# Window attention, residual convolution, convolution-cell grid and final convolution over eight images

A Trainium2 kernel in raw Bass, and a series of changes to it. Each change is traced through the code, then its result is given.

The kernel takes eight images through normalised window attention with a residual, a residual convolution, a 4 by 4 grid of convolution cells and a last convolution. Each `body(m)` walks a list of cells; every output of a cell is two units, and PE accumulates a unit in two of the four banks of `conv_ps` while ACT, helped by DVE for shared cells, adds the bias, applies the ReLU and stores into the row tiles `P` or the half tiles `S`. SP then copies neighbour rows into the halo partitions of those tiles, and Pool does the power step of the norms. Attention and the first convolution of later images run as side steps between the units. Semaphores order everything: `conv_done` and `relu_done` count units, `vec_relu_done` counts DVE's share, and the halo semaphores count DMAs.

## The inputs

The reference program's inputs, by name, type and shape:

~~~text
x: float32 [8, 16, 112, 112]
L0_conv_w_qkv: float32 [48, 16]
L0_conv_w_proj: float32 [16, 16]
L0_conv_b_proj: float32 [16]
L0_conv_rel_pos_h: float32 [7, 1]
L0_conv_rel_pos_w: float32 [7, 1]
L1_conv_weight: float32 [16, 144]
L2_conv_W: float32 [4, 4, 48, 48, 3, 3]
L2_conv_b: float32 [4, 4, 48]
L3_conv_weight_int8: float32 [16, 16, 3, 3]
L3_conv_scale_weight: float32 [16]
L3_conv_bias: float32 [16]
~~~

## The kernel

This version passes the check below. Parts that the changes do not touch are left out, as marked.

~~~python
import numpy as np
import concourse.bass as bass
from concourse import mybir
from contextlib import ExitStack
FP32 = mybir.dt.float32
BF16 = mybir.dt.bfloat16
ALU = mybir.AluOpType
ACT = mybir.ActivationFunctionType
AX = mybir.AxisListType
B, CH, H, W = 8, 16, 112, 112
PW = 4
WPX = PW * PW
BLK = 8
BROWS = H // 4
XW = W // 2
BP = BLK * CH
WROWS = BROWS // PW
CHUNK = PW * XW
NWIN = XW // PW
SUBS = 2
SW = NWIN // SUBS
NSUB = WROWS * SUBS
G = H // 2
HG = G // 2
XP = W + 2
EPS = 1e-5
COLS, ROWS = 4, 4
RIGHT, UP, DOWN = 0, 1, 2
NQ = 4
QG = G // NQ
QX = W // NQ
QN = QG * QX
def cell_outs(col, row):
    if col == COLS - 1:
        return [RIGHT] if row == ROWS - 1 else [DOWN]
    return {0: [DOWN, RIGHT], ROWS - 1: [UP, RIGHT]}.get(row, [DOWN, UP, RIGHT])
def has_pair(col, row):
    return col > 0
def has_single(col, row):
    return col == 0 or 0 < row < ROWS - 1
CELLS = [(c, r) for c in range(COLS) for r in range(ROWS)]
LAST = (COLS - 1, ROWS - 1)
HALF_OF = {(0, 0): 1, (0, 1): 0, (0, 2): 1, (1, 0): 2, (1, 1): 0, (2, 0): 1, (2, 1): 0, (3, 0): 1, (3, 1): 0}
INPUT = ("input", 2)
def out_place(col, row, out):
    if out == RIGHT:
        return ("pair", row, 0)
    if out == UP:
        return ("pair", row - 1, 1)
    return ("half", HALF_OF[col, row]) if (col, row) in HALF_OF else ("pair", 3, 1)
def in_places(col, row):
    if col == 0:
        return [INPUT if row == 0 else out_place(0, row - 1, DOWN)]
    got = [("pair", row, 0), ("pair", row, 1)]
    return got + ([out_place(col, row - 1, DOWN)] if has_single(col, row) else [])
def single_place(col, row):
    return in_places(col, row)[-1]
def strips_of(col, row, u):
    return (u, u + 2) if has_single(col, row) else (2 * u, 2 * u + 1)
BODY = [((3, 0), 1), ((2, 2), 1), ((3, 1), 1), ((2, 3), 1), ((0, 0), 0), ((3, 2), 1), ((0, 1), 0), ((3, 3), 1),
        ((0, 2), 0), ((1, 0), 0), ((0, 3), 0), ((1, 1), 0), ((1, 2), 0), ((2, 0), 0), ((1, 3), 0), ((2, 1), 0)]
EARLY_BODY = [x for x in BODY if not x[1]]
LATE_BODY = [x for x in BODY if x[1]]
def units_of(body):
    return [(cell, o, u) for cell, late in body for o in cell_outs(*cell) for u in range(2)]
UNITS_F, UNITS, UNITS_L = units_of(EARLY_BODY), units_of(BODY), units_of(LATE_BODY)
NF, NB, NL = len(UNITS_F), len(UNITS), len(UNITS_L)
NS = NF + (B - 1) * NB + NL
def body_of(m):
    return (EARLY_BODY if m < 0 else LATE_BODY if m == B - 1 else BODY) if isinstance(m, int) else BODY
def units_in(m):
    return units_of(body_of(m))
def unit_base(m):
    return 0 if isinstance(m, int) and m < 0 else m * NB + NF
def n_dmas(key):
    return 2 if key[0] == "pair" else 6
def count_halos():
    n = {}
    need = {}
    def wrote(m, what, key):
        n[key] = n.get(key, 0) + n_dmas(key)
        need[m, what] = [(key, n[key])]
    for m in range(-1, B):
        if m < B - 1:
            wrote(m, "conv1", INPUT)
            wrote(m, "input", INPUT)
        for (cell, late) in body_of(m):
            need[m, cell] = [(key, n[key]) for key in in_places(*cell)]
            for o in cell_outs(*cell) if cell != LAST else []:
                wrote(m, (cell, o), out_place(*cell, o))
# ... lines 91 to 93 left out
HALOS = count_halos()
def halo_values(m, what):
    if isinstance(m, int):
        return [(key, 16 * v) for key, v in HALOS[m, what]]
    got = []
    for (key, v), (_, v1) in zip(HALOS[0, what], HALOS[1, what]):
        for j in range(B - 2):
            assert (key, v + j * (v1 - v)) in HALOS[j, what]
        got.append((key, m * (16 * (v1 - v)) + 16 * v))
    return got
PE_FIRST = {0: [("qkv", 0, 0), ("conv1", 0, 0), ("conv1", 1, 0), ("mean2", 0, 0), ("var2", 0, 0), ("qkv", 1, 0)],
# ... lines 105 to 110 left out
PE_MID = {2: [("qkv", 1, 0)], 7: [("proj", 0, 0), ("qkv", 2, 0)], 12: [("proj", 1, 0), ("qkv", 3, 0)],
# ... lines 112 to 115 left out
PE_BEFORE = {2: [("qkv", 1, 0)], 7: [("proj", 0, 0), ("qkv", 2, 0)], 12: [("proj", 1, 0), ("qkv", 3, 0)],
# ... lines 117 to 120 left out
ACT_FIRST = {0: [("qkv", 0, 0), ("exp", 0, 0), ("qkv", 1, 0), ("exp", 1, 0)], 3: [("exp", 2, 0)],
# ... lines 122 to 125 left out
ACT_MID = {2: [("qkv", 1, 0), ("exp", 1, 0)], 5: [("exp", 2, 0)], 7: [("qkv", 2, 0), ("exp", 3, 0)],
# ... lines 127 to 130 left out
ACT_BEFORE = {2: [("qkv", 1, 0), ("exp", 1, 0)], 5: [("exp", 2, 0)], 7: [("qkv", 2, 0), ("exp", 3, 0)],
# ... lines 132 to 134 left out
SP_FIRST = {1: [("xb", 1), ("input", 0)], 30: [("xa", 2)], 44: [("conv1", 1)], 47: [("xb", 2)],
            49: [("input", 1)]}
SP_MID = {35: [("x3", -1)], 48: [("xa", 2)], 63: [("conv1", 1)], 66: [("xb", 2)], 67: [("input", 1)]}
SP_BEFORE = {35: [("x3", -1)], 62: [("conv1", 1)], 67: [("input", 1)]}
SP_LATE = {35: [("x3", -1)]}
SP_LAST = {NL - 4: [("last", 0)]}
SHARED_FIRST, SHARED_MID, SHARED_LATE, SHARED_LAST = [], [(0, 0), (0, 1), (0, 2), (0, 3)], [(0, 0), (0, 1), (0, 2), (0, 3)], [(3, 0), (2, 2), (3, 1), (2, 3), (3, 2)]
def shared_in(m):
    return {-1: SHARED_FIRST, B - 2: SHARED_LATE, B - 1: SHARED_LAST}.get(m, SHARED_MID) if isinstance(m, int) else SHARED_MID
def n_shared(m, end):
    return sum(cell in shared_in(m) for cell, _, _ in units_in(m)[:end])
def vec_value(m, k):
    ahead, per = n_shared(-1, NF), sum(cell in SHARED_MID for cell, _, _ in UNITS)
    if not isinstance(m, int):
        return m * per + ahead + n_shared(m, k + 1)
    if m < 0:
        return n_shared(m, k + 1)
    return ahead + min(m, B - 2) * per + (n_shared(B - 2, NB) if m == B - 1 else 0) + n_shared(m, k + 1)
def sides(m, first, mid, before, late={}, last={}):
    return {-1: first, B - 3: before, B - 2: late, B - 1: last}.get(m, mid) if isinstance(m, int) else mid
# ... lines 155 to 161 left out
W_ALL = _n
def conv_block(nc, x, wqkv, wproj, bproj, rel_bias, w1, wc, bc, w3, sw3, b3, g_all, ident, out):
    ctx = ExitStack()
    with ctx:
        def sb(name, shape, dt=FP32):
            return ctx.enter_context(nc.sbuf_tensor(name, shape, dt))
        def sem(name):
            return ctx.enter_context(nc.semaphore(name))
        x3_dram = nc.dram_tensor("x3_scratch", [B, 128, QG * W], FP32, kind="Internal").ap()
        prm_dram = nc.dram_tensor("prm_scratch", [2, B * 2 * CH], FP32, kind="Internal").ap()
        amax_dram = nc.dram_tensor("amax_scratch", [128], FP32, kind="Internal").ap()
        P = [sb(f"pair{r}", [128, G, XP]) for r in range(ROWS)]
        S = [sb(f"half{k}", [128, HG, XP]) for k in range(3)]
# ... lines 175 to 185 left out
        XA = sb("x_block", [BP, BROWS * XW])
        XB = sb("stream0", [128, QG, W])
        QKV = sb("qkv", [BP, 2, 3, CHUNK])
        E = sb("scores", [BP, 2, SW, WPX * WPX])
# ... lines 190 to 211 left out
        conv_ps = ctx.enter_context(nc.psum_tensor("conv_banks", [128, 4, 512], FP32))
        side_ps = ctx.enter_context(nc.psum_tensor("side_banks", [128, 3, 512], FP32))
        stat_ps = ctx.enter_context(nc.psum_tensor("stat_bank", [128, 512], FP32))
        relw = E[:, 0, 0, :]
        def stat(k):
            return stat_ps[:, CHUNK + 16 * k:CHUNK + 16 * (k + 1)]
        proj_ps = stat_ps[:, 0:CHUNK]
        E_LEN = SW * WPX * WPX
# ... lines 220 to 223 left out
        def row_max(m):
            return m[:].unsqueeze(2).to_broadcast([BP, SW * WPX, WPX])
        def first_sum(kind, j):
            return conv_ps[0:BP, 2 * (kind == "num") + j % 2, 0:SW * WPX]
        flat = [t[:].rearrange("p g x -> p (g x)") for t in (*P, *S)]
        XF = [flat[t][:, 0:G * W] for t in range(2)]
        VF = flat[2]
        Q = [flat[3].bitcast(BF16)[:, t * G * XP:(t + 1) * G * XP].rearrange("p (g x) -> p g x", g=G)
             for t in range(2)]
        QH = [flat[4 + t].bitcast(BF16).rearrange("p (g x) -> p g x", g=G) for t in range(2)]
        w3f = w_all[:, 0:6 * 128]
        w3b = w_all[:, 6 * 128:9 * 128].bitcast(BF16)
        amaxF = w_all[:, 9 * 128:10 * 128]
        consts_in = sem("consts_in")
        zeroed = sem("zeroed")
        half_set = sem("half_set")
        relb_ready = sem("relb_ready")
        x_in = sem("x_in")
        xb_in = sem("xb_in")
        w_in = sem("w_in")
        conv_done = sem("conv_done")
        relu_done = sem("relu_done")
        vec_relu_done = sem("vec_relu_done")
        added = sem("added")
        finished = sem("finished")
        conv1_done = sem("conv1_done")
        added1 = sem("added1")
        moved = sem("moved")
        side_chain = sem("side_chain")
        conv1_chain = sem("conv1_chain")
        main_chain = sem("main_chain")
        held = sem("held")
        sp_held = sem("sp_held")
        pe_held = sem("pe_held")
        norm_sems = [{n: sem(f"{n}{k}") for n in ("meanvar_ready", "mean_done", "spread_ready",
                                                  "var_done", "base_ready", "rstd_done", "norm_ready")}
                     for k in range(4)]
        xn_ready = sem("xn_ready")
        qkv_done = sem("qkv_done")
        qkv_ready = sem("qkv_ready")
        scores_ready = sem("scores_ready")
        exp_done = sem("exp_done")
        att_ready = sem("att_ready")
        first_chain = sem("first_chain")
        first_max_ready = sem("first_max_ready")
        first_den_done = sem("first_den_done")
        first_weighted = sem("first_weighted")
        first_num_done = sem("first_num_done")
        proj_done = sem("proj_done")
        x1_ready = sem("x1_ready")
        c_ready = sem("c_ready")
        x3_stored = sem("x3_stored")
        halo = {("pair", r, g): sem(f"halo_{r}_{g}") for r in range(ROWS) for g in range(2)}
        halo[INPUT] = sem("halo_input")
        halo |= {("half", k): sem(f"halo_half{k}") for k in range(3)}
        amax_ready = sem("amax_ready")
# ... lines 280 to 287 left out
        scales_ready = sem("scales_ready")
        v_ready = sem("v_ready")
        q_ready = sem("q_ready")
        q_halo = [[sem(f"q_halo{t}{h}") for h in range(2)] for t in range(2)]
        conv3_done = sem("conv3_done")
        scaled = sem("scaled")
        summed = sem("summed")
        out_stored = sem("out_stored")
        def wait_halos(eng, m, what, kinds=("pair", "half", "input")):
            for key, value in halo_values(m, what):
                if key[0] in kinds:
                    eng.wait_ge(halo[key], value)
        def unit_banks(k):
            return 2 * (k % 2)
        def unit_operands(k, cell, o, u, quarters):
            n = unit_banks(k)
            bias = 3 * CELLS.index(cell) + o
            key = out_place(*cell, o)
            far = has_single(*cell)
            for q in quarters:
                at = slice(32 * q, 32 * q + 32)
                cols = slice(1 + QX * q, 1 + QX * (q + 1))
                b_ap = b_cell[at, bias:bias + 1]
                if key[0] == "half" and far:
                    for h in range(2):
                        yield (S[key[1]][64 * h:64 * h + 32, QG * u:QG * (u + 1), cols],
                               conv_ps[at, n + h, 0:QN].rearrange("p (g j) -> p g j", j=QX), b_ap)
                    continue
                if key[0] == "half":
                    dst = S[key[1]][64 * u:64 * u + 32, :, cols].rearrange("p (b g) j -> p b g j", b=2)
                else:
                    own = P[key[1]][32 * key[2]:32 * key[2] + 32, :, cols]
                    if far:
                        dst = own.rearrange("p (b g) j -> p b g j", b=2)[:, :, QG * u:QG * (u + 1), :]
                    else:
                        dst = own[:, HG * u:HG * (u + 1), :].rearrange("p (b g) j -> p b g j", b=2)
                yield dst, conv_ps[at, n:n + 2, 0:QN].rearrange("p b (g j) -> p b g j", j=QX), b_ap
        def send_half(eng, key):
            T, s = S[key[1]], halo[key]
            for at in (0, 64):
                eng.dma_start(T[at + 32:at + 48, 1:HG], T[at + 16:at + 32, 0:HG - 1]).then_inc(s, 16)
                eng.dma_start(T[at + 48:at + 64, 0:HG - 1], T[at:at + 16, 1:HG]).then_inc(s, 16)
            eng.dma_start(T[96:112, 0], T[16:32, HG - 1]).then_inc(s, 16)
            eng.dma_start(T[48:64, HG - 1], T[64:80, 0]).then_inc(s, 16)
        block = ctx.enter_context(nc.Block())
        @block.sync
        def _(sp):
            def load_x(i):
                if not (isinstance(i, int) and i == 0):
                    sp.wait_ge(xn_ready, i * WROWS)
                for h in range(2):
                    for g in range(NQ):
                        at = 64 * h + 16 * g
                        sp.dma_start(XA[at:at + 16].rearrange("p (y w) -> p y w", w=XW),
                                     x[i][:, BROWS * g:BROWS * (g + 1), XW * h:XW * (h + 1)]).then_inc(x_in, 16)
            def load_xb(i):
                if not (isinstance(i, int) and i == 0):
                    sp.wait_ge(added1, i * NQ)
                for q in range(NQ):
                    for r in range(2):
                        at = 32 * q + 16 * r
                        sp.dma_start(XB[at:at + 16], x[i].rearrange("c (q g r) w -> q r c g w", q=NQ, r=2)[q, r]
                                     ).then_inc(xb_in, 16)
            def send_pair(key):
                T, own, s = P[key[1]], 32 * key[2], halo[key]
                at = 64 + own
                sp.dma_start(T[at:at + 16, 1:G], T[own + 16:own + 32, 0:G - 1]).then_inc(s, 16)
                sp.dma_start(T[at + 16:at + 32, 0:G - 1], T[own:own + 16, 1:G]).then_inc(s, 16)
            def send_input(i, which):
                sp.wait_ge(c_ready, i * 2 * NQ + (which + 1) * NQ)
                send_half(sp, INPUT)
            def side_step(m, kind, d):
                i = m + 1 + d
                if kind == "xb":
                    load_xb(i)
                elif kind == "xa":
                    load_x(i)
                elif kind == "conv1":
                    send_input(i, 0)
                elif kind == "input":
                    send_input(i, 1)
                elif kind == "x3":
                    store_x3(i)
                elif kind == "last":
                    sp.wait_ge(conv_done, NS - 4)
                    sp.sem_inc(sp_held, 1)
                    sp.wait_ge(x3_stored, (B - 1) * 16)
                    load_last(0, 0, 4)
                    load_last(1, 4, B - 1)
            def store_x3(i):
                sp.wait_ge(finished, i + 1)
                sp.dma_start(x3_dram[i], X2[:].rearrange("p g w -> p (g w)")).then_inc(x3_stored, 16)
            def load_last(t, first, end):
                for i in range(first, end):
                    o = 32 * (i % 4)
                    sp.dma_start(XF[t][o:o + 32].rearrange("p (q n) -> p q n", q=NQ),
                                 x3_dram[i].rearrange("(q p) n -> p q n", q=NQ)).then_inc(xf_in[t], 16)
            def body(m):
                for k, (cell, o, u) in enumerate(units_in(m)):
                    for kind, d in sides(m, SP_FIRST, SP_MID, SP_BEFORE, SP_LATE, SP_LAST).get(k, []):
                        side_step(m, kind, d)
                    if u == 1 and cell != LAST:
                        sp.wait_ge(relu_done, unit_base(m) + k + 1)
                        if cell in shared_in(m):
                            sp.sem_inc(sp_held, 1)
                            sp.wait_ge(vec_relu_done, vec_value(m, k))
                        key = out_place(*cell, o)
                        send_half(sp, key) if key[0] == "half" else send_pair(key)
            load_x(0)
            for dst, src in ((ga[:], g_all), (wq_sb[:], wqkv), (relb[:], rel_bias[0].partition_broadcast(BP)),
                             (relw, rel_bias[1].partition_broadcast(BP)), (wp_sb[:], wproj),
                             (bp_sb[:], bproj), (w_c1[:], w1), (b_cell[:], bc),
                             (swF[:, 0:1], sw3), (swF[:, 1:2], b3), (eye, ident)):
                sp.dma_start(dst, src).then_inc(consts_in, 16)
            sp.dma_start(w_all[:], wc).then_inc(w_in, 16)
            load_xb(0)
            load_x(1)
# ... lines 405 to 411 left out
            body(B - 1)
            sp.wait_ge(conv_done, NS)
            sp.dma_start(w3f, w3).then_inc(w3_in, 16)
            store_x3(B - 1)
# ... lines 416 to 428 left out
            for t in range(2):
                for h in range(2):
                    sp.wait_ge(q_ready, t * NQ + (HG // 14 + 1 if h == 0 else NQ))
                    lo, hi = h * HG, (h + 1) * HG
                    top, bot = max(lo, 1), min(hi, G - 1)
# ... lines 434 to 453 left out
            def clear(ap, counted, n):
                if n:
                    pool.wait_ge(counted, n)
                pool.memset(ap, 0.0).then_inc(counted, 1)
                return n + 1
            def rstd(i, k, nm, n):
                p = nm.shape[0]
                s = norm_sems[k]
                pool.wait_ge(s["base_ready"], i + 1)
                nc.gpsimd.tensor_tensor(nm[:, 2], nm[:, 1], minus_half[0:p, 0:n],
                                        ALU.pow).then_inc(s["rstd_done"], 1)
            def rstd_of(i, k):
                rstd(i, k, (nm0, nm1, nm2)[k][:].rearrange("p (k n) -> p k n", n=1), 1)
# ... lines 467 to 497 left out
        def _(act):
            def side_step(m, kind, k):
                i = m + 2
                if kind == "qkv":
                    act.wait_ge(qkv_done, i * WROWS + k + 1)
                    if isinstance(m, int) and m == -2:
                        act.wait_ge(first_weighted, SUBS * max(k - 1, 0))
                    else:
                        act.wait_ge(att_ready, i * NSUB + SUBS * max(k - 1, 0))
                    nc.scalar.activation(QKV[:, k % 2], side_ps[0:BP, :, 0:CHUNK], ACT.Copy
                                         ).then_inc(qkv_ready, 1)
                else:
                    act.wait_ge(scores_ready, i * NSUB + k + 1)
                    e = first_E[k % 4] if isinstance(m, int) and m == -2 else E[:, k % 2]
                    nc.scalar.activation(e, e, ACT.Exp).then_inc(exp_done, 1)
            def empty(m, k, cell, o, u):
                act.wait_ge(conv_done, unit_base(m) + k + (2 if cell == LAST and u == 0 else 1))
                if (cell, o, u) == ((0, 3), RIGHT, 0) and not (isinstance(m, int) and m < 0):
                    act.wait_ge(added, m + 1)
                if cell == LAST:
# ... lines 518 to 520 left out
                    src = conv_ps[:, n:n + 2, 0:QN].rearrange("p b (g j) -> p b g j", j=QX)
                    nc.scalar.activation(dst, src, ACT.Relu, bias=b_cell[:, bias:bias + 1]).then_inc(relu_done, 1)
                    return
                for dst, src, b_ap in unit_operands(k, cell, o, u, range(2 if cell in shared_in(m) else NQ)):
                    done = nc.scalar.activation(dst, src, ACT.Relu, bias=b_ap)
                done.then_inc(relu_done, 1)
            def body(m):
                for k, (cell, o, u) in enumerate(units_in(m)):
                    for kind, j, d in sides(m, ACT_FIRST, ACT_MID, ACT_BEFORE).get(k, []):
                        side_step(m + d, kind, j)
                    empty(m, k, cell, o, u)
# ... lines 532 to 558 left out
        def _(pe):
            def mean_step(i, k, mv, gmat, p, n=1):
                s = norm_sems[k]
                pe.wait_ge(s["meanvar_ready"], i + 1)
                nc.tensor.matmul(stat(k)[0:p, 0:n], gmat, mv[:, 0:n], start=True, stop=True).then_inc(s["mean_done"], 1)
            def var_step(i, k, mv, gmat, p, n=1):
                s = norm_sems[k]
                pe.wait_ge(s["spread_ready"], i + 1)
                nc.tensor.matmul(stat(k)[0:p, 0:2 * n], gmat, mv[:, 0:2 * n], start=True, stop=True
                                 ).then_inc(s["var_done"], 1)
            def conv1(i, attending, half):
# ... lines 570 to 572 left out
                else:
                    pe.wait_ge(added1, i * NQ + 1)
                pe.sem_inc(pe_held, 1)
                a, b = 2 * half, 2 * half + 1
                for xs in ((a, b), (b, a)):
                    for kx in range(3):
                        for s in range(NQ):
                            at = slice(64 * (s // 2), 64 * (s // 2) + 64)
                            xq = xs[s // 2]
                            rhs = S[INPUT[1]][at, QG * (s % 2):QG * (s % 2 + 1), QX * xq + kx:QX * (xq + 1) + kx]
                            done = nc.tensor.matmul(side_ps[32 * s:32 * s + 32, xq % 3, 0:QN],
                                                    w_c1[at, 32 * kx:32 * kx + 32], rhs, start=kx == 0, stop=kx == 2)
                done.then_inc(conv1_done, 1)
            def side_step(m, kind, k):
                i = m + 2
                if kind == "mean0":
                    if not (isinstance(i, int) and i == 0):
                        pe.wait_ge(norm_sems[1]["spread_ready"], i)
                        pe.sem_inc(pe_held, 1)
                    mean_step(i, 0, mv0, ga[:], BP)
                elif kind == "var0":
                    if not (isinstance(i, int) and i == 0):
                        pe.wait_ge(norm_sems[1]["base_ready"], i)
                        pe.sem_inc(pe_held, 1)
                    var_step(i, 0, mv0, ga[:], BP)
                elif kind == "mean1":
                    mean_step(i, 1, mv1, ga[:], BP)
                elif kind == "var1":
                    var_step(i, 1, mv1, ga[:], 128)
                elif kind == "mean2":
                    mean_step(m + 1, 2, mv2, ga[:], 128)
                elif kind == "var2":
                    var_step(m + 1, 2, mv2, ga[:], 128)
                elif kind == "conv1":
                    conv1(m + 1, 0 if isinstance(m, int) and m == B - 2 else 1, k)
                elif kind == "qkv":
                    pe.wait_ge(xn_ready, i * WROWS + k + 1)
                    pe.wait_ge(qkv_ready, i * WROWS + k)
                    if k and not (isinstance(m, int) and m == -2):
                        pe.wait_ge(added1, (m + 2) * NQ)
                    rhs = att[:, k % 3, :].rearrange("p (i w j) -> p w i j", i=PW, j=PW)
                    for o in range(3):
                        done = nc.tensor.matmul(side_ps[0:BP, o, 0:CHUNK], wq_sb[:, o, :], rhs, start=True, stop=True)
                    done.then_inc(qkv_done, 1)
                else:
                    pe.wait_ge(att_ready, i * NSUB + SUBS * (k + 1))
                    if not (isinstance(i, int) and i == 0 and k == 0):
                        pe.wait_ge(x1_ready, i * WROWS + k)
                    rhs = att[:, k % 3].rearrange("p (w g r j) -> p r g w j", g=2, r=2, j=PW)
                    for h in range(2):
                        dst = proj_ps.rearrange("p (g x) -> p g x", g=2)[:, :, XW * h:XW * (h + 1)]
                        for r in range(2):
                            done = nc.tensor.matmul(dst, wp_sb[:, h, r], rhs[:, r], start=r == 0, stop=r == 1)
                    done.then_inc(proj_done, 1)
            def conv_unit(m, k, cell, o, u, first):
                row = cell[1]
                n = unit_banks(k)
                if first:
                    wait_halos(pe, m, cell, ("pair",))
                if not (isinstance(m, int) and m < 0 and k < 2):
                    pe.wait_ge(relu_done, unit_base(m) + k - 1)
                    if k >= 2 and units_in(m)[k - 2][0] in shared_in(m):
                        pe.wait_ge(vec_relu_done, vec_value(m, k - 2))
                if cell == LAST:
                    for kx in range(3):
                        w = w_all[:, W_PAIR[cell, o] + 32 * kx:W_PAIR[cell, o] + 32 * kx + 32]
                        for b in range(2):
                            at = QX * (2 * u + b) + kx
                            for s in range(NQ):
                                done = nc.tensor.matmul(conv_ps[32 * s:32 * s + 32, n + b, 0:QN], w,
                                                        P[row][:, QG * s:QG * (s + 1), at:at + QX],
                                                        start=kx == 0, stop=kx == 2)
                    return done
                strips = strips_of(*cell, u)
                single = has_single(*cell)
                for kx in range(3) if has_pair(*cell) else []:
                    w = w_all[:, W_PAIR[cell, o] + 32 * kx:W_PAIR[cell, o] + 32 * kx + 32]
                    for b, s in enumerate(strips):
                        for q in range(NQ):
                            done = nc.tensor.matmul(conv_ps[32 * q:32 * q + 32, n + b, 0:QN], w,
                                                    P[row][:, QG * s:QG * (s + 1), QX * q + kx:QX * (q + 1) + kx],
                                                    start=kx == 0, stop=kx == 2 and not single)
                if single and first:
                    wait_halos(pe, m, cell, ("half",))
                if single and (first or not has_pair(*cell)):
                    pe.sem_inc(pe_held, 1)
                T = S[single_place(*cell)[1]] if single else None
                for kx in range(3) if single else []:
                    at = W_SINGLE[cell, o] + 32 * kx
                    for q in range(NQ):
                        for h in range(2):
                            rows = slice(64 * h, 64 * h + 64)
                            done = nc.tensor.matmul(conv_ps[32 * q:32 * q + 32, n + h, 0:QN], w_all[rows, at:at + 32],
                                                    T[rows, QG * u:QG * (u + 1), QX * q + kx:QX * (q + 1) + kx],
                                                    start=kx == 0 and not has_pair(*cell), stop=kx == 2)
                return done
            def body(m):
                seen = None
                for k, (cell, o, u) in enumerate(units_in(m)):
                    for kind, j, d in sides(m, PE_FIRST, PE_MID, PE_BEFORE).get(k, []):
                        side_step(m + d, kind, j)
                    if cell == (0, 0) and cell != seen:
                        wait_halos(pe, m, "input")
                    conv_unit(m, k, cell, o, u, cell != seen).then_inc(conv_done, 1)
                    seen = cell
            pe.wait_ge(consts_in, N_CONST * 16)
            def first_sums(kind, j, done_sem):
                e = first_E[j % 4].rearrange("p w (a b) -> p (w a) b", b=WPX)
                for b in range(WPX):
                    done = nc.tensor.matmul(first_sum(kind, j), eye, e[:, :, b], start=b == 0, stop=b == WPX - 1)
                done.then_inc(done_sem, 1)
            side_step(-2, "mean0", 0)
            side_step(-2, "var0", 0)
            side_step(-2, "qkv", 0)
            def first_den(j):
                pe.wait_ge(exp_done, j + 1)
                if j >= 2:
                    pe.wait_ge(att_ready, j - 1)
                first_sums("den", j, first_den_done)
            side_step(-2, "qkv", 1)
            first_den(0)
            for j in range(NSUB):
                if j % SUBS == 1 and j > SUBS:
                    side_step(-2, "proj", (j - 3) // SUBS)
                if j % SUBS == 1 and (j + 3) // SUBS < WROWS:
# ... lines 698 to 721 left out
            pe.wait_ge(q_zeroed, N_QZERO)
            pe.wait_ge(relu_done, NS)
            for s in range(28):
                t, g = s // 14, 4 * (s % 14)
                if g % HG == 0:
                    pe.wait_ge(q_halo[t][g // HG], 8 * 16)
                if s >= 4:
                    pe.wait_ge(summed, s - 4 + 1)
                for q in range(6):
                    T, dx = (Q, QH)[q // 3][t], q % 3
                    done = nc.tensor.matmul(conv_ps[:, s % 4, 0:4 * W], w3b[:, q * 128:(q + 1) * 128],
                                            T[:, g:g + 4, dx:dx + W], start=q == 0, stop=q == 5)
                done.then_inc(conv3_done, 1)
        @block.vector
        def _(dve):
            class Chain:
                def __init__(self, s, per_image):
                    self.s, self.per, self.n, self.i = s, per_image, 0, 0
                def start(self, i):
                    self.i, self.n = i, 0
                def inc(self, ins):
                    self.n += 1
                    return ins.then_inc(self.s, 1)
                def wait(self):
                    dve.wait_ge(self.s, self.i * self.per + self.n)
                def hold(self):
                    self.wait()
                    dve.sem_inc(held, 1)
                def end(self):
                    assert self.n == self.per, self.n
# ... lines 752 to 756 left out
            def centre(i, k, ch, mv, dev, n=1):
                s = norm_sems[k]
                p = mv.shape[0]
                dve.wait_ge(s["mean_done"], i + 1)
                ch.inc(nc.vector.tensor_tensor(dev, mv[:, 0:n], stat(k)[0:p, 0:n], ALU.subtract))
                ch.wait()
                ch.inc(nc.vector.tensor_tensor(dev, dev, dev, ALU.mult))
                ch.wait()
                nc.vector.tensor_tensor(mv[:, n:2 * n], mv[:, n:2 * n], dev, ALU.add).then_inc(s["spread_ready"], 1)
# ... lines 766 to 776 left out
            def norm(i, k, ch, mv, dev, nm, n=1):
                centre(i, k, ch, mv, dev, n)
                spread(i, k, ch, nm, n)
            def block_stats(k, rows, st, mv, ch):
                for c in range(NQ):
                    ch.inc(nc.vector.bn_stats(st[:, c, :], rows[:, c * QN:(c + 1) * QN]))
                ch.hold()
                nc.vector.bn_aggr(mv[:], st[:].rearrange("p c k -> p (c k)")).then_inc(norm_sems[k]["meanvar_ready"], 1)
            def normalise_chunk(i, k):
                if k == 0:
                    dve.wait_ge(norm_sems[0]["norm_ready"], i + 1)
                    dve.sem_inc(held, 1)
                dve.wait_ge(proj_done, i * WROWS + max(k - 2, 0))
                nc.vector.tensor_scalar(att[:, k % 3], XA[:, k * CHUNK:(k + 1) * CHUNK], nm0[:, 2:3], nm0[:, 3:4],
                                        ALU.mult, ALU.add).then_inc(xn_ready, 1)
            def normalise_stream(n, nm, i, last_read=None):
                X = (XB, X1)[n - 1]
                dve.wait_ge(norm_sems[n]["norm_ready"], i + 1)
                if n == 1 and last_read is not None:
                    dve.sem_inc(held, 1)
                    dve.wait_ge(conv_done, last_read)
                for q in range(NQ):
                    at = slice(32 * q, 32 * q + 32)
                    h, lo = q // 2, QG * (q % 2)
                    nc.vector.tensor_scalar(S[INPUT[1]][64 * h:64 * h + 32, lo:lo + QG, 1:W + 1], X[at], nm[at, 2:3],
                                            nm[at, 3:4], ALU.mult, ALU.add).then_inc(c_ready, 1)
            def empty(m, cells):
                for k, (cell, o, u) in enumerate(units_in(m)):
                    if cell not in cells:
                        continue
                    dve.wait_ge(conv_done, unit_base(m) + k + 1)
                    for dst, src, b_ap in unit_operands(k, cell, o, u, range(2, NQ)):
                        done = nc.vector.tensor_scalar(dst, src, b_ap, 0.0, ALU.add, ALU.max)
                    done.then_inc(vec_relu_done, 1)
            def products(i, j, ch, e):
                k, s = divmod(j, SUBS)
# ... lines 813 to 823 left out
            def scores(i, j, ch, e, m):
                ea = e.rearrange("p w (a b) -> p (w a) b", a=WPX)
                products(i, j, ch, e)
                dve.wait_ge(scores_ready, i * NSUB + j)
                ch.inc(nc.vector.tensor_reduce(m[:], ea, AX.X, ALU.max))
                ch.wait()
                nc.vector.tensor_tensor(ea, ea, row_max(m), ALU.subtract).then_inc(scores_ready, 1)
# ... lines 831 to 847 left out
            def residual(i, k):
                dve.wait_ge(proj_done, i * WROWS + k + 1)
                if k == 0:
                    dve.sem_inc(held, 1)
                    dve.wait_ge(xb_in, (i + 1) * N_LOAD * 16)
                rows = XB[:].rearrange("p g w -> p (g w)")[:, k * CHUNK:(k + 1) * CHUNK]
                nc.vector.scalar_tensor_tensor(rows, proj_ps, bp_sb[:, 0:1], rows, ALU.add, ALU.add
                                               ).then_inc(x1_ready, 1)
            def stream_stats(ch, X, st):
                rows = X[:].rearrange("p g w -> p (g w)")
                for c in range(NQ):
                    ch.inc(nc.vector.bn_stats(st[:, c, :], rows[:, c * QN:(c + 1) * QN]))
            def first_weigh(j):
                k, s = divmod(j, SUBS)
                lo, hi = s * SW * WPX, (s + 1) * SW * WPX
                e4 = first_E[j % 4].rearrange("p w (a b) -> p w a b", a=WPX)
                v = QKV[:, k % 2, 2, lo:hi].rearrange("p (w a) -> p w a", a=WPX).unsqueeze(2).to_broadcast([BP, SW, WPX, WPX])
                dve.wait_ge(first_den_done, j + 1)
                nc.vector.tensor_tensor(e4, e4, v, ALU.mult).then_inc(first_weighted, 1)
# ... lines 867 to 912 left out
            def add_conv1(i):
                second.start(i)
                for xq in range(NQ):
                    dve.wait_ge(conv1_done, i * 2 + xq // 2 + 1)
                    cols = slice(QX * xq, QX * (xq + 1))
                    src = side_ps[:, xq % 3, 0:QN].rearrange("p (g j) -> p g j", j=QX)
                    nc.vector.tensor_tensor(X1[:, :, cols], src, XB[:, :, cols], ALU.add).then_inc(added1, 1)
                dve.wait_ge(added1, (i + 1) * NQ)
                stream_stats(second, X1, st2)
# ... lines 922 to 927 left out
            def finish(m, i):
                main_.start(i)
                dve.wait_ge(moved, i + 1)
                dve.sem_inc(held, 1)
                dve.wait_ge(relu_done, unit_base(m) + 1 + units_in(m).index((LAST, RIGHT, 1)))
                nc.vector.tensor_tensor(X2[:], P[3][:, 1:1 + QG, 1:W + 1], X2[:], ALU.add).then_inc(added, 1)
                dve.wait_ge(added, i + 1)
                stream_stats(main_, X2, st3)
                rows = X2[:].rearrange("p g w -> p (g w)")
                main_.inc(nc.vector.tensor_reduce(cur3[:, 2:3], rows, AX.X, ALU.max))
                nc.vector.tensor_reduce(cur3[:, 3:4], rows, AX.X, ALU.min).then_inc(finished, 1)
                main_.hold()
                main_.inc(nc.vector.bn_aggr(cur3[:, 0:2], st3[:].rearrange("p c k -> p (c k)")))
# ... lines 941 to 944 left out
            def move_stream(i):
                if not (isinstance(i, int) and i == 0):
                    dve.wait_ge(x3_stored, i * 16)
                nc.vector.tensor_copy(X2[:], X1[:]).then_inc(moved, 1)
            def body(m):
                early, late = isinstance(m, int) and m < 0, isinstance(m, int) and m >= B - 2
                if late:
                    if m < B - 1:
                        add_conv1(m + 1)
                        empty(m, SHARED_LATE[:-1])
                        finish(m, m)
                        empty(m, SHARED_LATE[-1:])
                        move_stream(m + 1)
                    else:
                        empty(m, SHARED_LAST)
                        finish(m, m)
                    return
                i = m + 2
                side.start(i - 1)
                scores(i, 0, side, E[:, 0], mx)
                add_conv1(m + 1)
                for j in range(NSUB):
                    if j % SUBS == 0 and j // SUBS + 1 < WROWS:
                        normalise_chunk(i, j // SUBS + 1)
                    if j + 1 < NSUB:
                        scores(i, j + 1, side, E[:, (j + 1) % 2], mx)
                    if not early and j == 7:
                        empty(m, [(0, 3)])
                    weigh(i, j)
                    if not early and j == 4:
                        empty(m, [(0, 0)])
                    if not early and j == 5:
                        empty(m, [(0, 1)])
                    if not early and j == 6:
                        empty(m, [(0, 2)])
                    if not early and j == 6:
                        finish(m, m)
                    if j == 9:
                        move_stream(m + 1)
                    if j > SUBS and j % SUBS == 1:
                        residual(i, j // SUBS - 1)
                last_read = unit_base(m) + 1 + units_in(m).index(((1, 1), RIGHT, 1))
                more = not (isinstance(m, int) and m == B - 3)
                turn(i, side, last_read, more)
                if more:
                    side.end()
# ... lines 991 to 1017 left out
            dve.wait_ge(w3_in, 16)
            dve.wait_ge(conv_done, NS)
            nc.vector.tensor_copy(w3b, w3f).then_inc(w3_ready, 1)
            dve.wait_ge(prm_in, 9 * 16)
# ... lines 1022 to 1041 left out
            for s in range(28):
                t, g = s // 14, 4 * (s % 14)
                xc = XF[t][:, g * W:(g + 4) * W]
                dve.wait_ge(scaled, s + 1)
                nc.vector.tensor_tensor(xc, conv_ps[:, s % 4, 0:4 * W], xc, ALU.add).then_inc(summed, 1)
N_CONST = 11
N_LOAD = 2 * NQ
N_ZERO = 5 * ROWS + 3 * 3
N_QZERO = 8
ROUND = 1.5 * 2.0 ** 23
SIDE_CHAIN = 2 * (NQ + 3) + NSUB * 7
CONV1_CHAIN = NQ + 3
MAIN_CHAIN = NQ + 3
def _stationary(w, out, chans, kx, kind):
    lhs = np.zeros((128, 32), w.dtype)
    for blk in range(8):
# ... lines 1058 to 1065 left out
def _arrays(a):
# ... lines 1067 to 1088 left out
    bc = np.tile(a["L2_conv_b"].reshape(len(CELLS) * 3, CH).T, (8, 1))
# ... lines 1090 to 1102 left out
    g_all = np.tile(same, (BLK, BLK)) / (2 * BLK)
    return {
        "x": x, "wqkv": wqkv, "wproj": wproj, "bproj": np.tile(a["L0_conv_b_proj"], BLK)[:, None],
        "rel_bias": rel, "w1": w1s, "wc": wc, "bc": bc, "w3": w3.reshape(128, -1),
        "sw3": np.tile(a["L3_conv_scale_weight"], 8)[:, None], "b3": np.tile(a["L3_conv_bias"], 8)[:, None],
# ... lines 1108 to 1110 left out
def kernel(**inputs):
# ... lines 1112 to 1117 left out
    args = [nc.dram_tensor(n, v.shape, mybir.dt.from_np(v.dtype), kind="ExternalInput").ap()
            for n, v in arrays.items()]
    args.append(nc.dram_tensor("out_dram", (B, CH, H, W), FP32, kind="ExternalOutput").ap())
# ... lines 1121 to 1124 left out
~~~

## The check

Each version is built for the chip and then run in the instruction-level simulator with its race detector on. The run must end, and the outputs must be finite and agree with the reference within bounds. A version can fail by a data race (a PSUM bank conflict among them), a semaphore race, a deadlock, NaN or inf, wrong values, a read of memory that it has not written, or a refusal by the build. The simulator fills memory that was never written with NaN and refuses most reads of bytes that still belong to an earlier tile.

## Change 1, to the kernel above

This one passes the check and is taken as given; a later change starts from it.

~~~diff
--- before.py
+++ after.py
@@ -255,6 +255,7 @@
         held = sem("held")
         sp_held = sem("sp_held")
         pe_held = sem("pe_held")
+        part_done = sem("part_done")
         norm_sems = [{n: sem(f"{n}{k}") for n in ("meanvar_ready", "mean_done", "spread_ready",
                                                   "var_done", "base_ready", "rstd_done", "norm_ready")}
                      for k in range(4)]
@@ -666,6 +667,33 @@
                                                     T[rows, QG * u:QG * (u + 1), QX * q + kx:QX * (q + 1) + kx],
                                                     start=kx == 0 and not has_pair(*cell), stop=kx == 2)
                 return done
+            def first_cell_units(m, k, o):
+                cell = (0, 0)
+                if not (isinstance(m, int) and m < 0 and k < 2):
+                    pe.wait_ge(relu_done, unit_base(m) + k)
+                    for j in (k - 2, k - 1):
+                        if units_in(m)[j][0] in shared_in(m):
+                            pe.wait_ge(vec_relu_done, vec_value(m, j))
+                pe.sem_inc(pe_held, 1)
+                T = S[single_place(*cell)[1]]
+                for kx in range(3):
+                    at = W_SINGLE[cell, o] + 32 * kx
+                    for phase in range(2):
+                        for part in (1, 0):
+                            u = (phase + part) % 2
+                            for q in range(NQ):
+                                for h in range(2):
+                                    rows = slice(64 * h + 32 * part, 64 * h + 32 * part + 32)
+                                    done = nc.tensor.matmul(
+                                        conv_ps[32 * q:32 * q + 32, 2 * u + h, 0:QN], w_all[rows, at:at + 32],
+                                        T[rows, QG * u:QG * (u + 1), QX * q + kx:QX * (q + 1) + kx],
+                                        start=kx == 0 and phase == 0, stop=kx == 2 and phase == 1)
+                            if kx == 2 and phase == 1:
+                                done.then_inc(conv_done, 1)
+                        if not (kx == 2 and phase == 1):
+                            done.then_inc(part_done, 1)
+                            pe.wait_ge(part_done, (m + 1) * 10 + (5 if o == RIGHT else 0) + 2 * kx + phase + 1)
+                            pe.sem_inc(pe_held, 1)
             def body(m):
                 seen = None
                 for k, (cell, o, u) in enumerate(units_in(m)):
~~~

## Change 2, to the kernel above

~~~diff
--- before.py
+++ after.py
@@ -30,6 +30,8 @@
 QG = G // NQ
 QX = W // NQ
 QN = QG * QX
+BG = HG // NQ
+BX = W // 2
 def cell_outs(col, row):
     if col == COLS - 1:
         return [RIGHT] if row == ROWS - 1 else [DOWN]
@@ -306,22 +308,24 @@
             far = has_single(*cell)
             for q in quarters:
                 at = slice(32 * q, 32 * q + 32)
-                cols = slice(1 + QX * q, 1 + QX * (q + 1))
+                top = BG * (q // 2)
+                cols = slice(1 + BX * (q % 2), 1 + BX * (q % 2 + 1))
                 b_ap = b_cell[at, bias:bias + 1]
                 if key[0] == "half" and far:
                     for h in range(2):
-                        yield (S[key[1]][64 * h:64 * h + 32, QG * u:QG * (u + 1), cols],
-                               conv_ps[at, n + h, 0:QN].rearrange("p (g j) -> p g j", j=QX), b_ap)
+                        yield (S[key[1]][64 * h:64 * h + 32, QG * u + top:QG * u + top + BG, cols],
+                               conv_ps[at, n + h, 0:QN].rearrange("p (g j) -> p g j", j=BX), b_ap)
                     continue
                 if key[0] == "half":
-                    dst = S[key[1]][64 * u:64 * u + 32, :, cols].rearrange("p (b g) j -> p b g j", b=2)
+                    dst = S[key[1]][64 * u:64 * u + 32, :, cols].rearrange("p (b g) j -> p b g j", b=2
+                                                                           )[:, :, top:top + BG]
                 else:
                     own = P[key[1]][32 * key[2]:32 * key[2] + 32, :, cols]
                     if far:
-                        dst = own.rearrange("p (b g) j -> p b g j", b=2)[:, :, QG * u:QG * (u + 1), :]
+                        dst = own.rearrange("p (b g) j -> p b g j", b=2)[:, :, QG * u + top:QG * u + top + BG]
                     else:
-                        dst = own[:, HG * u:HG * (u + 1), :].rearrange("p (b g) j -> p b g j", b=2)
-                yield dst, conv_ps[at, n:n + 2, 0:QN].rearrange("p b (g j) -> p b g j", j=QX), b_ap
+                        dst = own[:, HG * u:HG * (u + 1), :].rearrange("p (b g) j -> p b g j", b=2)[:, :, top:top + BG]
+                yield dst, conv_ps[at, n:n + 2, 0:QN].rearrange("p b (g j) -> p b g j", j=BX), b_ap
         def send_half(eng, key):
             T, s = S[key[1]], halo[key]
             for at in (0, 64):
@@ -650,7 +654,8 @@
                     for b, s in enumerate(strips):
                         for q in range(NQ):
                             done = nc.tensor.matmul(conv_ps[32 * q:32 * q + 32, n + b, 0:QN], w,
-                                                    P[row][:, QG * s:QG * (s + 1), QX * q + kx:QX * (q + 1) + kx],
+                                                    P[row][:, QG * s + BG * (q // 2):QG * s + BG * (q // 2 + 1),
+                                                           BX * (q % 2) + kx:BX * (q % 2 + 1) + kx],
                                                     start=kx == 0, stop=kx == 2 and not single)
                 if single and first:
                     wait_halos(pe, m, cell, ("half",))
@@ -663,7 +668,8 @@
                         for h in range(2):
                             rows = slice(64 * h, 64 * h + 64)
                             done = nc.tensor.matmul(conv_ps[32 * q:32 * q + 32, n + h, 0:QN], w_all[rows, at:at + 32],
-                                                    T[rows, QG * u:QG * (u + 1), QX * q + kx:QX * (q + 1) + kx],
+                                                    T[rows, QG * u + BG * (q // 2):QG * u + BG * (q // 2 + 1),
+                                                      BX * (q % 2) + kx:BX * (q % 2 + 1) + kx],
                                                     start=kx == 0 and not has_pair(*cell), stop=kx == 2)
                 return done
             def body(m):
~~~

The change makes each quarter of a conv unit outside LAST a block of BG rows by BX columns instead of QG rows by QX columns. Two things are to be checked: whether unit_operands stores each conv_ps element at the pixel for which conv_unit computed it, and whether unit u=0 of an output stored into P[row] leaves intact everything that unit u=1 reads there.

HG is 28, so BG is 7, BX is 56, and a quarter holds 7 * 56 = 392 = QN elements. Element (g, j) of quarter q in bank n + b comes from row `QG * s + BG * (q // 2)` plus g and pixel column `BX * (q % 2)` plus j. The single matmuls use the same offsets in half h, and strips (u, u + 2) are strip u of halves 0 and 1, so both land in one bank. unit_operands adds the same `top`; its `cols` start one later for the padding column. Its rearranges with b=2 split into halves when `far` and into strips 2u and 2u + 1 otherwise, as strips_of does. Store and computation agree, and four quarters tile 14 by 112 once.

Of a cell's outputs only RIGHT goes to P[row], and cell_outs puts it last. When far, u=0 stores rows 0-13 and 28-41 while u=1 reads 14-27 and 42-55; otherwise it is 0-27 against 28-55. The matmuls take no row outside their strip, and send_pair writes the halo partitions only after unit u=1 is stored. LAST keeps its own branches.

Verdict: it passes the check.

Result: the version passed the check.

## Change 3, on top of change 1

~~~diff
--- before.py
+++ after.py
@@ -701,7 +701,11 @@
                         side_step(m + d, kind, j)
                     if cell == (0, 0) and cell != seen:
                         wait_halos(pe, m, "input")
-                    conv_unit(m, k, cell, o, u, cell != seen).then_inc(conv_done, 1)
+                    if cell == (0, 0):
+                        if u == 0:
+                            first_cell_units(m, k, o)
+                    else:
+                        conv_unit(m, k, cell, o, u, cell != seen).then_inc(conv_done, 1)
                     seen = cell
             pe.wait_ge(consts_in, N_CONST * 16)
             def first_sums(kind, j, done_sem):
~~~

The change has body issue both units of each cell (0, 0) output through first_cell_units at u == 0, and nothing but side steps at u == 1. Two things are to be checked: whether part_done keeps different row tiles from writing one conv_ps bank and quadrant at once, and whether the waits on relu_done and vec_relu_done, with the side steps' new order, can always be met.

Within a phase `u = (phase + part) % 2` gives each part its own u, so bank `2 * u + h` receives only the row tile at 64h + 32 * part. The next phase brings that bank its other row tile. The last matmul of each of an output's first five phases increments part_done; the waits count 5 per output, 10 per body. The Trainium skill's TensorE page has matmuls complete in program order, so one increment covers its phase. conv_done rises twice, u=0 first, and every k used is even, matching unit_banks.

A call needs units through k - 1 emptied, and side step k + 1 now follows it. In body(-1), ACT's steps at 0 need qkv 0 and 1, PE's at 0. In later bodies k is 14 or 16. DVE reaches `empty(m, [(0, 0)])` needing qkv through 2 and proj 0, PE's by index 7; the exps it needs lie before ACT's store of unit 16, because unit 16 already waited on DVE's store of unit 14. ACT's qkv 4 and exp 6 need DVE's pass j = 5, behind unit 17's conv_done; unit 17 already waited on unit 15's store, so neither precedes that store. Qkv 3 is PE's at 12. Body B - 2 has no PE side steps.

Verdict: it passes the check.

Result: the version passed the check.

## Change 4, on top of change 2

~~~diff
--- before.py
+++ after.py
@@ -30,7 +30,7 @@
 QG = G // NQ
 QX = W // NQ
 QN = QG * QX
-BG = HG // NQ
+BG = QG // 2
 BX = W // 2
 def cell_outs(col, row):
     if col == COLS - 1:
@@ -654,8 +654,7 @@
                     for b, s in enumerate(strips):
                         for q in range(NQ):
                             done = nc.tensor.matmul(conv_ps[32 * q:32 * q + 32, n + b, 0:QN], w,
-                                                    P[row][:, QG * s + BG * (q // 2):QG * s + BG * (q // 2 + 1),
-                                                           BX * (q % 2) + kx:BX * (q % 2 + 1) + kx],
+                                                    P[row][:, QG * s:QG * (s + 1), QX * q + kx:QX * (q + 1) + kx],
                                                     start=kx == 0, stop=kx == 2 and not single)
                 if single and first:
                     wait_halos(pe, m, cell, ("half",))
~~~

The change writes BG as QG // 2 and returns the pair matmuls of conv_unit to tiles of QG rows by QX columns. Two things are to be checked: whether BG * BX still equals QN, and whether the pair matmuls, the single matmuls and unit_operands all assign the same pixel to each element of conv_ps.

QG is 14, so `BG = QG // 2` is 7, and 7 * 56 = 392 = QN. A tile of QG by QX is 14 * 28 = 392 as well, so every pattern on a bank has the same element count and the sizes agree.

The pair matmuls read `P[row][:, QG * s:QG * (s + 1), QX * q + kx:QX * (q + 1) + kx]`: element e of quarter q is row e // 28, column 28q + e % 28 of the strip. unit_operands splits the bank with `j=BX` and stores e at row 7 * (q // 2) + e // 56, column 56 * (q % 2) + e % 56. For q = 0 and e = 28 the pixel computed is (1, 0) and the pixel stored is (0, 28).

Cell (1, 0), the first with a pair input, has no single matmuls, so its outputs are stored permuted. In (1, 1) the single matmuls use BG by BX blocks, so one element sums taps of two different pixels. The outputs feed later cells up to P[3], which finish adds to X2. The rows read and stored per unit are unchanged, so no order breaks; the values are wrong.

Verdict: it gives wrong values.

Result: the version gave wrong values.

~~~text
output 0 (8, 16, 112, 112): relative error 8.001e-01 (under 2e-2 is asked for); farthest at (1, 6, 33, 100): 58.107513427734375 for 655.4248046875
~~~

## Change 5, on top of change 2

~~~diff
--- before.py
+++ after.py
@@ -57,8 +57,8 @@
     return got + ([out_place(col, row - 1, DOWN)] if has_single(col, row) else [])
 def single_place(col, row):
     return in_places(col, row)[-1]
-def strips_of(col, row, u):
-    return (u, u + 2) if has_single(col, row) else (2 * u, 2 * u + 1)
+def places_of(col, row, u):
+    return ((0, u), (1, u)) if has_single(col, row) else ((u, 0), (u, 1))
 BODY = [((3, 0), 1), ((2, 2), 1), ((3, 1), 1), ((2, 3), 1), ((0, 0), 0), ((3, 2), 1), ((0, 1), 0), ((3, 3), 1),
         ((0, 2), 0), ((1, 0), 0), ((0, 3), 0), ((1, 1), 0), ((1, 2), 0), ((2, 0), 0), ((1, 3), 0), ((2, 1), 0)]
 EARLY_BODY = [x for x in BODY if not x[1]]
@@ -308,23 +308,23 @@
             far = has_single(*cell)
             for q in quarters:
                 at = slice(32 * q, 32 * q + 32)
-                top = BG * (q // 2)
-                cols = slice(1 + BX * (q % 2), 1 + BX * (q % 2 + 1))
+                rows = slice(BG * q, BG * (q + 1))
+                cols = slice(1 + BX * u, 1 + BX * (u + 1))
                 b_ap = b_cell[at, bias:bias + 1]
                 if key[0] == "half" and far:
                     for h in range(2):
-                        yield (S[key[1]][64 * h:64 * h + 32, QG * u + top:QG * u + top + BG, cols],
+                        yield (S[key[1]][64 * h:64 * h + 32, rows, cols],
                                conv_ps[at, n + h, 0:QN].rearrange("p (g j) -> p g j", j=BX), b_ap)
                     continue
                 if key[0] == "half":
-                    dst = S[key[1]][64 * u:64 * u + 32, :, cols].rearrange("p (b g) j -> p b g j", b=2
-                                                                           )[:, :, top:top + BG]
+                    dst = S[key[1]][64 * u:64 * u + 32, rows, 1:1 + W].rearrange("p g (b j) -> p b g j", b=2)
                 else:
-                    own = P[key[1]][32 * key[2]:32 * key[2] + 32, :, cols]
+                    own = P[key[1]][32 * key[2]:32 * key[2] + 32]
                     if far:
-                        dst = own.rearrange("p (b g) j -> p b g j", b=2)[:, :, QG * u + top:QG * u + top + BG]
+                        dst = own[:, :, cols].rearrange("p (b g) j -> p b g j", b=2)[:, :, rows, :]
                     else:
-                        dst = own[:, HG * u:HG * (u + 1), :].rearrange("p (b g) j -> p b g j", b=2)[:, :, top:top + BG]
+                        dst = own[:, HG * u + BG * q:HG * u + BG * (q + 1), 1:1 + W].rearrange(
+                            "p g (b j) -> p b g j", b=2)
                 yield dst, conv_ps[at, n:n + 2, 0:QN].rearrange("p b (g j) -> p b g j", j=BX), b_ap
         def send_half(eng, key):
             T, s = S[key[1]], halo[key]
@@ -647,15 +647,15 @@
                                                         P[row][:, QG * s:QG * (s + 1), at:at + QX],
                                                         start=kx == 0, stop=kx == 2)
                     return done
-                strips = strips_of(*cell, u)
+                places = places_of(*cell, u)
                 single = has_single(*cell)
                 for kx in range(3) if has_pair(*cell) else []:
                     w = w_all[:, W_PAIR[cell, o] + 32 * kx:W_PAIR[cell, o] + 32 * kx + 32]
-                    for b, s in enumerate(strips):
+                    for b, (h, xh) in enumerate(places):
                         for q in range(NQ):
                             done = nc.tensor.matmul(conv_ps[32 * q:32 * q + 32, n + b, 0:QN], w,
-                                                    P[row][:, QG * s + BG * (q // 2):QG * s + BG * (q // 2 + 1),
-                                                           BX * (q % 2) + kx:BX * (q % 2 + 1) + kx],
+                                                    P[row][:, HG * h + BG * q:HG * h + BG * (q + 1),
+                                                           BX * xh + kx:BX * (xh + 1) + kx],
                                                     start=kx == 0, stop=kx == 2 and not single)
                 if single and first:
                     wait_halos(pe, m, cell, ("half",))
@@ -668,8 +668,7 @@
                         for h in range(2):
                             rows = slice(64 * h, 64 * h + 64)
                             done = nc.tensor.matmul(conv_ps[32 * q:32 * q + 32, n + h, 0:QN], w_all[rows, at:at + 32],
-                                                    T[rows, QG * u + BG * (q // 2):QG * u + BG * (q // 2 + 1),
-                                                      BX * (q % 2) + kx:BX * (q % 2 + 1) + kx],
+                                                    T[rows, BG * q:BG * (q + 1), BX * u + kx:BX * (u + 1) + kx],
                                                     start=kx == 0 and not has_pair(*cell), stop=kx == 2)
                 return done
             def body(m):
~~~

The change replaces strips_of by places_of, so that a unit of a has_single cell covers one half of the columns, and each quarter covers BG rows. Two things are to be checked: whether unit_operands and conv_unit agree on the pixel behind each conv_ps element, and whether the columns of P[row] that unit u=1 reads still hold the cell's input after unit u=0 is stored.

For a has_single cell places_of returns ((0, u), (1, u)): bank n + b holds rows 28b + 7q onward and columns 56u onward. The single matmuls take the same block of half h, and unit_operands stores with the same `rows` and `cols`. For other cells bank n + b holds rows 28u + 7q and columns 56b, and `"p g (b j) -> p b g j"` splits the row alike. The pixels agree.

Cell (1, 1) has a pair and a single input, and its RIGHT output goes to P[1], where its pair input lies. In body(-1) 24 units precede the cell, so RIGHT is units 28 and 29. ACT stores unit 28 once conv_done is 29: pixels 0-55, tile columns 1-56. Unit 29 reads `BX * xh + kx:BX * (xh + 1) + kx`, at kx = 0 tile columns 56-111. Column 56 is in both, since the first output pixel needs its left neighbour.

Unit 29 waits for relu_done 28, the store of unit 27, and in `empty` the store of unit 28 waits for no matmul after unit 28's. Nothing orders ACT's write of column 56 against PE's read of it: a data race on pair1.

Verdict: it fails with a data race.

Result: the version failed with a data race.

~~~text
RaceCondition: Single-core race (core 0)
WRITE(pair1) without proper synchronization with prior op READ(pair1) which is PE instruction #1404, but this WRITE is only synchronized with PE instructions through #1403.
Prior Instruction I-4592 :  PE Matmult wait:S[relu_done]>=28 out=[dt.float32@conv_banks_set+1024:[[2048, 32], [1, 392]]] in=[dt.float32@pair1_set+56:[[6384, 128], [114, 7], [1, 56]], dt.float32@w_cells_set+1536:[[4608, 128], [1, 32]]] start_tensor_calc=True stop_tensor_calc=False tile_size=(128, 32) tile_position=(0, 0) 
Current Instruction I-1462 : ACT Activation wait:S[conv_done]>=29 out=[dt.float32@pair1_set+1:[[6384, 32], [3192, 2], [114, 7], [1, 56]]] in=[dt.float32@conv_banks_set:[[2048, 32], [512, 2], [1, 392]], dt.float32@b_cells_set+15:[[48, 32], [1, 1]], 1, 0] func=ActivationFunctionType.Relu 
~~~

## Change 6, on top of change 2

This one passes the check and is taken as given; later changes start from it.

~~~diff
--- before.py
+++ after.py
@@ -30,7 +30,7 @@
 QG = G // NQ
 QX = W // NQ
 QN = QG * QX
-BG = HG // NQ
+BG = QG // 2
 BX = W // 2
 def cell_outs(col, row):
     if col == COLS - 1:
~~~

## Change 7, on top of change 6

~~~diff
--- before.py
+++ after.py
@@ -668,8 +668,7 @@
                         for h in range(2):
                             rows = slice(64 * h, 64 * h + 64)
                             done = nc.tensor.matmul(conv_ps[32 * q:32 * q + 32, n + h, 0:QN], w_all[rows, at:at + 32],
-                                                    T[rows, QG * u + BG * (q // 2):QG * u + BG * (q // 2 + 1),
-                                                      BX * (q % 2) + kx:BX * (q % 2 + 1) + kx],
+                                                    T[rows, QG * u:QG * (u + 1), QX * q + kx:QX * (q + 1) + kx],
                                                     start=kx == 0 and not has_pair(*cell), stop=kx == 2)
                 return done
             def body(m):
~~~

The change returns the single matmuls of conv_unit to tiles of QG rows by QX columns and leaves the pair matmuls and unit_operands as they were. Two things are to be checked: whether the pair and single matmuls of one cell add the same pixel into each conv_ps element, and whether unit_operands stores each element at the pixel that the single matmuls computed.

In cell (1, 1) both kinds of matmul accumulate into the same banks, because `start=kx == 0 and not has_pair(*cell)` is false for the single ones. The pair matmuls use 7 rows of 56: element 28 of quarter 0 is strip row 0, column 28. The single matmuls now read `T[rows, QG * u:QG * (u + 1), QX * q + kx:QX * (q + 1) + kx]`, 14 rows of 28: element 28 is row 1, column 0. One element of conv_ps thus sums the pair part of one pixel and the single part of another.

unit_operands reads each bank with `j=BX` and stores element e of quarter q at row 7 * (q // 2) + e // 56, column 56 * (q % 2) + e % 56. Cell (0, 0), the first computed, has only single matmuls, so its element 28 of quarter 0 is computed for (1, 0) and stored at (0, 28).

Both layouts hold 392 elements and touch the same rows per unit, so sizes and ordering stand. The permuted outputs feed the later cells up to P[3], which finish adds to X2, and the output is wrong.

Verdict: it gives wrong values.

Result: the version gave wrong values.

~~~text
output 0 (8, 16, 112, 112): relative error 7.988e-01 (under 2e-2 is asked for); farthest at (5, 6, 76, 107): 4.506612300872803 for 476.8651428222656
~~~
